# A change to a kernel

A Trainium2 kernel in Tile for eight cores. Each change is traced through the code before it is run; then its result is given, and at the end why.

## The inputs

From the reference program:

~~~python
kernel_name = 'mk_adaln_d1_jaxref_r8_66064e'
~~~

The reference program's inputs, by name, type and shape, before any split over the cores:

~~~text
L0_attn_x: bfloat16 [8, 512, 128]
L0_attn_Wq: bfloat16 [128, 128]
L0_attn_bq: bfloat16 [128]
L0_attn_Wk: bfloat16 [128, 128]
L0_attn_bk: bfloat16 [128]
L0_attn_Wv: bfloat16 [128, 128]
L0_attn_bv: bfloat16 [128]
L0_attn_Wo: bfloat16 [128, 128]
L0_attn_bo: bfloat16 [128]
L0_ffn_gamma: bfloat16 [128]
L0_ffn_beta: bfloat16 [128]
L0_ffn_Wg: bfloat16 [8, 128]
L0_ffn_bg: bfloat16 [8]
L0_ffn_W1: bfloat16 [8, 512, 128]
L0_ffn_b1: bfloat16 [8, 512]
L0_ffn_W2: bfloat16 [8, 128, 512]
L0_ffn_b2: bfloat16 [8, 128]
L0_c: bfloat16 [8, 128]
L0_wmod: bfloat16 [128, 768]
~~~

## The kernel

This version passes the check below.

~~~python
import contextlib
from concourse import mybir
F32 = mybir.dt.float32
BF = mybir.dt.bfloat16
ALU = mybir.AluOpType
ACT = mybir.ActivationFunctionType
AX = mybir.AxisListType
ET = mybir.EngineType
def input_shard_spec():
    ax = ("core_a", "core_b", "hbm")
    return {"L0_attn_x": (ax, None, None), "L0_c": (ax, None)}
def kernel(tc, ins, outs):
    nc = tc.nc
    with contextlib.ExitStack() as ctx:
        ctx.enter_context(tc.manual_schedule(engines={ET.Activation, ET.PE, ET.DVE, ET.Pool, ET.SP}))
        _body(tc, nc, ins, outs[0], ctx)
def _body(tc, nc, ins, out, ctx):
    V, S, G, T, SP = nc.vector, nc.scalar, nc.gpsimd, nc.tensor, nc.sync
    P, J, D, H, E, DF = 128, 4, 128, 16, 8, 512
    s = float((8 ** 0.5) ** (-0.25))
    cp = ctx.enter_context(tc.tile_pool(name="const", bufs=1))
    wp = ctx.enter_context(tc.tile_pool(name="work", bufs=1))
    gp = ctx.enter_context(tc.tile_pool(name="gel", bufs=7))
    ph = ctx.enter_context(tc.psum_pool(name="ph", bufs=3))
    pt = ctx.enter_context(tc.psum_pool(name="pt", bufs=2))
    py = ctx.enter_context(tc.psum_pool(name="py", bufs=3))
    def c(shape, dt, name):
        return cp.tile(shape, dt, name=name)
    def w_(shape, dt, name):
        return wp.tile(shape, dt, name=name)
    S.preload_act_table_set("natural_log_exp_and_others")
    x = c([P, J, D], BF, "x")
    SP.dma_start(out=x[:], in_=ins["L0_attn_x"][0].rearrange("(p j) d -> p j d", p=P))
    ccol = c([P, 1], BF, "ccol")
    gam = c([P, 2], BF, "gam")
    wmod = c([P, 6, D], BF, "wmod")
    wqv = c([P, 2, D], BF, "wqv")
    b1 = c([1, E * DF], BF, "b1")
    with nc.allow_non_contiguous_dma(reason="128 element columns"):
        S.dma_start(out=ccol[:], in_=ins["L0_c"].rearrange("o d -> d o"))
        S.dma_start(out=wmod[:], in_=ins["L0_wmod"].rearrange("d (k f) -> d k f", k=6))
        SP.dma_start(out=wqv[:, 0, :], in_=ins["L0_attn_Wq"][:, :])
        SP.dma_start(out=wqv[:, 1, :], in_=ins["L0_attn_Wv"][:, :])
        SP.dma_start(out=gam[:, 0:1], in_=ins["L0_ffn_gamma"].rearrange("(d o) -> d o", o=1))
        SP.dma_start(out=gam[:, 1:2], in_=ins["L0_ffn_beta"].rearrange("(d o) -> d o", o=1))
        SP.dma_start(out=b1[:], in_=ins["L0_ffn_b1"].rearrange("(o e) f -> o (e f)", o=1))
    w1t = c([P, 1, E * DF], BF, "w1t")
    SP.dma_start_transpose(out=w1t[:], in_=ins["L0_ffn_W1"].rearrange("e f d -> (e f) d"))
    wo = c([P, D], BF, "wo")
    SP.dma_start(out=wo[:], in_=ins["L0_attn_Wo"][:, :])
    bo = c([1, D], BF, "bo")
    SP.dma_start(out=bo[:], in_=ins["L0_attn_bo"][None, :])
    wg = c([E, D], BF, "wg")
    SP.dma_start(out=wg[:], in_=ins["L0_ffn_Wg"][:, :])
    bg = c([1, E], BF, "bg")
    SP.dma_start(out=bg[:], in_=ins["L0_ffn_bg"][None, :])
    b2 = c([E, D], BF, "b2")
    SP.dma_start(out=b2[:], in_=ins["L0_ffn_b2"][:, :])
    w2t = c([P, 4, E * D], BF, "w2t")
    SP.dma_start_transpose(out=w2t[:], in_=ins["L0_ffn_W2"].rearrange("e d f -> (e d) f"))
    bqv = c([P, 2, D], BF, "bqv")
    G.memset(bqv[:], 0.0)
    G.dma_start(out=bqv[0:1, 0, :], in_=ins["L0_attn_bq"][None, :])
    G.dma_start(out=bqv[0:1, 1, :], in_=ins["L0_attn_bv"][None, :])
    ident = c([P, P], BF, "ident")
    G.memset(ident[:], 0.0)
    G.affine_select(out=ident[:], in_=ident[:], compare_op=ALU.not_equal, fill=1.0, base=0,
                    pattern=[[-1, P]], channel_multiplier=1)
    drop = c([P, P], BF, "drop")
    G.affine_select(out=drop[:], in_=ident[:], compare_op=ALU.not_equal, fill=-1.0, base=-127,
                    pattern=[[0, P]], channel_multiplier=1)
    mask = c([P, H, 8], BF, "mask")
    G.memset(mask[:], s * s)
    G.affine_select(out=mask[:], in_=mask[:], compare_op=ALU.is_ge, fill=0.0, base=0,
                    pattern=[[-8, H], [0, 8]], channel_multiplier=1)
    G.affine_select(out=mask[:], in_=mask[:], compare_op=ALU.is_ge, fill=0.0, base=7,
                    pattern=[[8, H], [0, 8]], channel_multiplier=-1)
    half = c([P, 64], F32, "half")
    G.memset(half[:], -0.5)
    ones = c([P, P], BF, "ones")
    V.memset(ones[:], 1.0)
    negs = c([P, P], BF, "negs")
    V.memset(negs[:], -1.0)
    epst = c([P, 1], F32, "epst")
    V.memset(epst[:], 1e-5)
    elast = c([1, P], BF, "elast")
    V.memset(elast[:], 0.0)
    V.memset(elast[:, P - 1:P], 1.0)
    xn3 = w_([P, J, D], BF, "xn3")
    V.memset(xn3[:, :, D - 1:D], 1.0)
    def warm(n):
        dps = py.tile([P, 4, P], F32, name="dps", tag="y")
        for _ in range(n):
            T.matmul(dps[:], lhsT=ones[:], rhs=ones[:].unsqueeze(1).to_broadcast([P, 4, P]), start=True, stop=True)
    def rstd_act(var_ap, n, name):
        ln = w_([P, n], F32, name + "ln")
        S.activation(out=ln[:], in_=var_ap, func=ACT.Ln, bias=epst[:])
        r = w_([P, n], F32, name + "rs")
        S.activation(out=r[:], in_=ln[:], func=ACT.Exp, scale=-0.5)
        return r
    def rstd_of(var_ap, n, name):
        r = w_([P, n], F32, name + "rs")
        G.tensor_scalar_add(r[:], var_ap, 1e-5)
        G.tensor_tensor(out=r[:], in0=r[:], in1=half[:, 0:n], op=ALU.pow)
        return r
    st1 = w_([P, J, 6], F32, "st1")
    mv1 = w_([P, J, 2], F32, "mv1")
    xn1 = w_([P, J, D], BF, "xn1")
    h1t = w_([P, J, P], BF, "h1t")
    en = w_([P, 1], F32, "en")
    S.activation(out=en[:], in_=ccol[:], func=ACT.Exp, scale=-1.0)
    V.bn_stats(out=st1[:, 0, :], in_=x[:, 0, :])
    V.bn_stats(out=st1[:, 1, :], in_=x[:, 1, :])
    V.tensor_scalar_add(en[:], en[:], 1.0)
    V.bn_aggr(out=mv1[:, 0, :], in_=st1[:, 0, :])
    V.bn_aggr(out=mv1[:, 1, :], in_=st1[:, 1, :])
    V.reciprocal(en[:], en[:])
    V.bn_stats(out=st1[:, 2, :], in_=x[:, 2, :])
    sil = w_([P, 1], F32, "sil")
    V.tensor_tensor(out=sil[:], in0=en[:], in1=ccol[:], op=ALU.mult)
    V.bn_stats(out=st1[:, 3, :], in_=x[:, 3, :])
    shl = w_([P, 2], BF, "shl")
    V.tensor_copy(out=shl[:, 0:1], in_=sil[:])
    V.bn_aggr(out=mv1[:, 2, :], in_=st1[:, 2, :])
    V.bn_aggr(out=mv1[:, 3, :], in_=st1[:, 3, :])
    V.tensor_tensor(out=shl[:, 1:2], in0=sil[:], in1=shl[:, 0:1], op=ALU.subtract)
    r1 = [rstd_act(mv1[:, 2 * h:2 * h + 2, 1], 2, "l1%d" % h) for h in range(2)]
    warm(8)
    mcol_ps = pt.tile([P, 2], F32, name="mcol_ps", tag="t")
    for k in range(2):
        for i in range(2):
            T.matmul(mcol_ps[:, k:k + 1], lhsT=wmod[:, k, :], rhs=shl[:, i:i + 1], start=(i == 0), stop=(i == 1))
    def ln1(hf):
        h1_ps = pt.tile([P, 2, P], BF, name="h1_ps", tag="t")
        for i, j in enumerate((2 * hf, 2 * hf + 1)):
            V.tensor_scalar(out=xn1[:, j, :], in0=x[:, j, :], scalar1=mv1[:, j, 0:1], scalar2=r1[hf][:, i:i + 1],
                            op0=ALU.subtract, op1=ALU.mult)
            T.transpose(h1_ps[:, i, :], xn1[:, j, :], ident[:])
        return h1_ps
    h1a = ln1(0)
    mcol = w_([P, 2], F32, "mcol")
    V.tensor_copy(out=mcol[:, 0:1], in_=mcol_ps[:, 0:1])
    V.tensor_scalar_add(mcol[:, 1:2], mcol_ps[:, 1:2], 1.0)
    h1b = ln1(1)
    V.tensor_scalar(out=h1t[:, 0:2, :], in0=h1a[:], scalar1=mcol[:, 1:2], scalar2=mcol[:, 0:1],
                    op0=ALU.mult, op1=ALU.add)
    S.activation(out=h1t[:, 2:4, :], in_=h1b[:], func=ACT.Identity, scale=mcol[:, 1:2], bias=mcol[:, 0:1])
    q_ps = []
    for hf in range(2):
        qp = ph.tile([P, 2, 2, D], F32, name="qp", tag="h")
        q_ps.append(qp)
        T.matmul(qp[:], lhsT=ones[:], rhs=bqv[:].unsqueeze(1).to_broadcast([P, 2, 2, D]), start=True, stop=False)
    for hf in range(2):
        for i in range(2):
            T.matmul(q_ps[hf][:, i], lhsT=h1t[:, 2 * hf + i, :], rhs=wqv[:], start=False, stop=(i == 1))
    sbc = w_([P, 2, P], BF, "sbc")
    for i in range(2):
        V.tensor_copy(out=sbc[:, i, :], in_=shl[:, i:i + 1].to_broadcast([P, P]))
    gamf = c([P, 2], F32, "gamf")
    V.tensor_copy(out=gamf[:], in_=gam[:])
    R = c([P, P], BF, "R")
    V.tensor_scalar_mul(R[:], drop[:], gamf[:, 0:1])
    V.tensor_copy(out=R[:, P - 1:P], in_=gam[:, 1:2])
    w1f = c([P, E, DF], BF, "w1f")
    def fold_w1(ex):
        fp = ph.tile([P, DF], F32, name="fp", tag="h")
        T.matmul(fp[:], lhsT=R[:], rhs=w1t[:, 0, ex * DF:(ex + 1) * DF], start=True, stop=False)
        T.matmul(fp[:], lhsT=elast[:], rhs=b1[:, ex * DF:(ex + 1) * DF], start=False, stop=True)
        S.copy(out=w1f[:, ex, :], in_=fp[:])
    mrow_ps = py.tile([P, 4, D], F32, name="mrow_ps", tag="y")
    for i in range(2):
        T.matmul(mrow_ps[:], lhsT=sbc[:, i, :], rhs=wmod[:, 2:6, :], start=(i == 0), stop=(i == 1))
    warm(1)
    v = w_([P, J, D], BF, "v")
    qs = w_([P, J, H, 8], BF, "qs")
    qt = w_([P, J, P], BF, "qt")
    mneg = w_([P, 2], F32, "mneg")
    mr = c([P, 4, D], F32, "mr")
    qmax = w_([P, J, H], F32, "qmax")
    qd = w_([P, J, H, 8], F32, "qd")
    e = w_([P, J, H, 8], BF, "e")
    es = w_([P, J, H], F32, "es")
    hs = [slice(0, 2), slice(2, 4)]
    B4 = [P, 2, H, 8]
    for hf in range(2):
        q5 = q_ps[hf][:, :, 0, :].rearrange("p j (h c) -> p j h c", c=8)
        V.tensor_reduce(out=qmax[:, hs[hf]], in_=q5, axis=AX.X, op=ALU.max)
    for hf in range(2):
        q5 = q_ps[hf][:, :, 0, :].rearrange("p j (h c) -> p j h c", c=8)
        V.tensor_tensor(out=qd[:, hs[hf]], in0=q5, in1=qmax[:, hs[hf]].unsqueeze(3).to_broadcast(B4), op=ALU.subtract)
        if hf == 0:
            S.copy(out=mr[:, 0, :], in_=mrow_ps[:, 0, :])
        S.activation(out=e[:, hs[hf]], in_=qd[:, hs[hf]], func=ACT.Exp)
    for hf in range(2):
        S.copy(out=v[:, hs[hf], :], in_=q_ps[hf][:, :, 1, :])
    S.copy(out=mr[:, 1:4, :], in_=mrow_ps[:, 1:4, :])
    qsf = qs[:].rearrange("p j h c -> p j (h c)")
    V.tensor_reduce(out=es[:, hs[0]], in_=e[:, hs[0]], axis=AX.X, op=ALU.add)
    V.reciprocal(es[:, hs[0]], es[:, hs[0]])
    V.tensor_reduce(out=es[:, hs[1]], in_=e[:, hs[1]], axis=AX.X, op=ALU.add)
    V.tensor_tensor(out=qs[:, hs[0]], in0=e[:, hs[0]], in1=es[:, hs[0]].unsqueeze(3).to_broadcast(B4), op=ALU.mult)
    V.reciprocal(es[:, hs[1]], es[:, hs[1]])
    V.tensor_tensor(out=qs[:, hs[1]], in0=e[:, hs[1]], in1=es[:, hs[1]].unsqueeze(3).to_broadcast(B4), op=ALU.mult)
    fold_w1(0)
    warm(1)
    fold_w1(1)
    warm(1)
    kin_ps = py.tile([P, J, D], F32, name="kin_ps", tag="y")
    qtps = []
    for hf in range(2):
        qtp = pt.tile([P, 2, P], BF, name="qtp", tag="t")
        for i in range(2):
            T.transpose(qtp[:, i, :], qsf[:, 2 * hf + i, :], ident[:])
        V.tensor_reduce(out=mneg[:, hf:hf + 1], in_=qtp[:], axis=AX.XY, op=ALU.max)
        qtps.append(qtp)
        if hf == 0:
            fold_w1(2)
    T.matmul(kin_ps[:], lhsT=ident[:], rhs=qsf, start=True, stop=False)
    fold_w1(3)
    gt = c([P, 4, D], F32, "gt")
    gates = c([P, 2, D], F32, "gates")
    wog = c([P, D], BF, "wog")
    bog = c([P, D], BF, "bog")
    G.memset(bog[:], 0.0)
    def gate(i, k):
        g = mr[:, k, :]
        G.tensor_scalar(out=gt[:, 2 + i, :], in0=g, scalar1=0.0, scalar2=2.0, op0=ALU.is_ge, op1=ALU.mult)
        G.tensor_scalar_add(gt[:, 2 + i, :], gt[:, 2 + i, :], -1.0)
        G.tensor_tensor(out=gt[:, i, :], in0=gt[:, 2 + i, :], in1=g, op=ALU.mult)
        G.tensor_scalar_max(gt[:, i, :], gt[:, i, :], 0.25)
        G.tensor_tensor(out=gates[:, i, :], in0=gt[:, 2 + i, :], in1=gt[:, i, :], op=ALU.mult)
    gate(0, 0)
    G.tensor_tensor(out=wog[:], in0=wo[:], in1=gates[:, 0, :], op=ALU.mult)
    G.tensor_tensor(out=bog[0:1, :], in0=bo[:], in1=gates[0:1, 0, :], op=ALU.mult)
    G.tensor_scalar_add(mr[:, 2, :], mr[:, 2, :], 1.0)
    gate(1, 3)
    mbc = w_([P, P], BF, "mbc")
    V.scalar_tensor_tensor(out=mbc[:], in0=mneg[:, 0:1].to_broadcast([P, P]), scalar=mneg[:, 1:2], in1=negs[:],
                           op0=ALU.max, op1=ALU.mult)
    T.matmul(kin_ps[:], lhsT=mbc[:], rhs=ident[:].unsqueeze(1).to_broadcast([P, J, D]), start=False, stop=True)
    ek = w_([P, J, D], BF, "ek")
    S.activation(out=ek[:], in_=kin_ps[:], func=ACT.Exp, scale=s)
    for hf in range(2):
        S.copy(out=qt[:, hs[hf], :], in_=qtps[hf][:])
    warm(1)
    x1_ps = []
    for hf in range(2):
        xp = py.tile([P, 2, D], F32, name="xp", tag="y")
        x1_ps.append(xp)
        T.matmul(xp[:], lhsT=ident[:], rhs=x[:, hs[hf], :], start=True, stop=False)
        T.matmul(xp[:], lhsT=ones[:], rhs=bog[:].unsqueeze(1).to_broadcast([P, 2, D]), start=False, stop=False)
        if hf == 0:
            ct_ps = ph.tile([P, P], F32, name="ct_ps", tag="h")
            sum_ps = pt.tile([P, 1], F32, name="sum_ps", tag="t")
            for j in range(J):
                T.matmul(ct_ps[:], lhsT=v[:, j, :], rhs=ek[:, j, :], start=(j == 0), stop=(j == J - 1))
            for j in range(J):
                T.matmul(sum_ps[:], lhsT=ek[:, j, :], rhs=ones[:, 0:1], start=(j == 0), stop=(j == J - 1))
    fold_w1(4)
    ct = w_([P, P], BF, "ct")
    V.tensor_tensor(out=ct[:], in0=ct_ps[:], in1=mask[:].rearrange("p h c -> p (h c)"), op=ALU.mult)
    rk = w_([P, 1], F32, "rk")
    V.reciprocal(rk[:], sum_ps[:])
    m_ps = ph.tile([P, D], F32, name="m_ps", tag="h")
    T.matmul(m_ps[:], lhsT=ct[:], rhs=wog[:], start=True, stop=True)
    fold_w1(5)
    mm = w_([P, D], BF, "mm")
    V.tensor_scalar_mul(mm[:], m_ps[:], rk[:])
    for j in range(J):
        T.matmul(x1_ps[j // 2][:, j % 2, :], lhsT=qt[:, j, :], rhs=mm[:], start=False, stop=(j % 2 == 1))
    wgt_ps = pt.tile([P, E], BF, name="wgt_ps", tag="t")
    T.transpose(wgt_ps[:], wg[:], ident[0:E, 0:E])
    wgt = c([P, E], BF, "wgt")
    S.copy(out=wgt[:], in_=wgt_ps[:])
    wgf_ps = pt.tile([P, E], F32, name="wgf_ps", tag="t")
    T.matmul(wgf_ps[:], lhsT=R[:], rhs=wgt[:], start=True, stop=False)
    T.matmul(wgf_ps[:], lhsT=elast[:], rhs=bg[:], start=False, stop=True)
    wghl = c([P, 2, E], BF, "wghl")
    S.copy(out=wghl[:, 0, :], in_=wgf_ps[:])
    st2 = w_([P, J, 6], F32, "st2")
    mv2 = w_([P, J, 2], F32, "mv2")
    st3 = w_([P, J, 6], F32, "st3")
    mv3 = w_([P, J, 2], F32, "mv3")
    t1 = w_([P, J, D], F32, "t1")
    h2 = w_([P, J, D], F32, "h2")
    x1s = w_([P, J, D], F32, "x1s")
    xft = w_([P, J, P], BF, "xft")
    def X1(j):
        return x1_ps[j // 2][:, j % 2, :]
    def bn(j, st, mv, src):
        V.bn_stats(out=st[:, j, :], in_=src)
    def T1(j):
        V.scalar_tensor_tensor(out=t1[:, j, :], in0=X1(j), scalar=mv2[:, j, 0:1], in1=mr[:, 2, :],
                               op0=ALU.subtract, op1=ALU.mult)
    def H2(j):
        V.scalar_tensor_tensor(out=h2[:, j, :], in0=t1[:, j, :], scalar=r2[j], in1=mr[:, 1, :],
                               op0=ALU.mult, op1=ALU.add)
    def XN3(j):
        V.tensor_scalar(out=xn3[:, j, 0:D - 1], in0=h2[:, j, 0:D - 1], scalar1=mv3[:, j, 0:1],
                        scalar2=r3[j], op0=ALU.subtract, op1=ALU.mult)
    def AG(j, mv, st):
        V.bn_aggr(out=mv[:, j, :], in_=st[:, j, :])
    r2 = [None] * J
    r3 = [None] * J
    def R2(j, f):
        r = f(mv2[:, j:j + 2, 1], 2, "r2%d" % j)
        r2[j], r2[j + 1] = r[:, 0:1], r[:, 1:2]
    def R3(j, n, f):
        r = f(mv3[:, j:j + n, 1], n, "r3%d" % j)
        for k in range(n):
            r3[j + k] = r[:, k:k + 1]
    def B2(j):
        bn(j, st2, mv2, X1(j))
    def B3(j):
        bn(j, st3, mv3, h2[:, j, :])
    def XFT(j, eng=None):
        xf_ps = pt.tile([P, P], BF, name="xf_ps", tag="t")
        T.transpose(xf_ps[:], xn3[:, j, :], ident[:])
        if eng is V:
            V.tensor_copy(out=xft[:, j, :], in_=xf_ps[:])
        else:
            S.copy(out=xft[:, j, :], in_=xf_ps[:])
    B2(0)
    B2(1)
    AG(0, mv2, st2)
    AG(1, mv2, st2)
    R2(0, rstd_act)
    T1(0)
    B2(2)
    B2(3)
    S.copy(out=x1s[:, 0:2, :], in_=x1_ps[0][:])
    H2(0)
    AG(2, mv2, st2)
    B3(0)
    AG(3, mv2, st2)
    R2(2, rstd_of)
    AG(0, mv3, st3)
    R3(0, 1, rstd_act)
    S.preload_act_table(ACT.Gelu)
    fold_w1(6)
    fold_w1(7)
    S.copy(out=x1s[:, 2:4, :], in_=x1_ps[1][:])
    warm(2)
    T1(1)
    H2(1)
    XN3(0)
    B3(1)
    XFT(0, V)
    AG(1, mv3, st3)
    R3(1, 1, rstd_of)
    V.tensor_tensor(out=wghl[:, 1, :], in0=wgf_ps[:], in1=wghl[:, 0, :], op=ALU.subtract)
    w2g = c([P, 4, 2, D], BF, "w2g")
    w2v = w2t[:].rearrange("p f (e d) -> p f e d", e=E)
    late = [lambda: T1(2), lambda: H2(2), lambda: XN3(1), lambda: T1(3), lambda: H2(3)]
    later = [lambda: B3(2), lambda: B3(3), lambda: (AG(2, mv3, st3), AG(3, mv3, st3), R3(2, 2, rstd_of)),
             lambda: XN3(2), lambda: XN3(3)]
    def weave(steps, other):
        for k, st in enumerate(steps):
            st()
            if other and k % 2 == 0:
                other.pop(0)()
    w = w_([P, J, E], F32, "w")
    mine = w_([P, J, D], BF, "mine")
    def logits(j, n):
        lg = pt.tile([P, n, E], F32, name="lg_ps", tag="t")
        for i in range(n):
            for k in range(2):
                T.matmul(lg[:, i, :], lhsT=xft[:, j + i, :], rhs=wghl[:, k, :], start=(k == 0), stop=(k == 1))
        return lg
    def gating(hf, n, lg):
        h = slice(hf, hf + n)
        n3 = [P, n, E]
        t8, ld, sel, th, dn, pe = [w_(n3, F32, "%s%d" % (k, hf)) for k in ("t8", "ld", "sel", "th", "dn", "pe")]
        zs = w_([P, n, 2], F32, "zs%d" % hf)
        den = w_([P, n], F32, "den%d" % hf)
        return [
            lambda: [V.max(out=t8[:, i, :], in_=lg[:, i, :]) for i in range(n)],
            lambda: (V.tensor_tensor(out=ld[:], in0=lg[:], in1=t8[:, :, 0:1].to_broadcast(n3), op=ALU.subtract),
                     S.activation(out=th[:], in_=ld[:], func=ACT.Tanh, scale=0.5)),
            lambda: V.tensor_tensor(out=sel[:], in0=lg[:], in1=t8[:, :, 1:2].to_broadcast(n3), op=ALU.is_ge),
            lambda: V.tensor_scalar(out=dn[:], in0=th[:], scalar1=-1.0, scalar2=1.0, op0=ALU.mult, op1=ALU.add),
            lambda: V.reciprocal(dn[:], dn[:]),
            lambda: V.scalar_tensor_tensor(out=pe[:], in0=th[:], scalar=1.0, in1=dn[:], op0=ALU.add, op1=ALU.mult),
            lambda: V.tensor_reduce(out=zs[:, :, 0], in_=pe[:], axis=AX.X, op=ALU.add),
            lambda: V.tensor_tensor(out=pe[:], in0=pe[:], in1=sel[:], op=ALU.mult),
            lambda: V.tensor_reduce(out=zs[:, :, 1], in_=pe[:], axis=AX.X, op=ALU.add),
            lambda: V.scalar_tensor_tensor(out=den[:], in0=zs[:, :, 0], scalar=1e-8, in1=zs[:, :, 1], op0=ALU.mult,
                                           op1=ALU.add),
            lambda: V.reciprocal(den[:], den[:]),
            lambda: V.tensor_tensor(out=w[:, h, :], in0=pe[:], in1=den[:].unsqueeze(2).to_broadcast(n3), op=ALU.mult),
        ]
    def bias2(j, n):
        wb = w_([P, n, E], BF, "wb%d" % j)
        V.tensor_copy(out=wb[:], in_=w[:, j:j + n, :])
        wt_ps = pt.tile([E, n, P], BF, name="wt_ps", tag="t")
        for i in range(n):
            T.transpose(wt_ps[:, i, :], wb[:, i, :], ident[:])
        wt = w_([E, n, P], BF, "wt%d" % j)
        V.tensor_copy(out=wt[:], in_=wt_ps[:])
        return wt
    def bias2_add(j, n, wt):
        ab_ps = pt.tile([P, n, D], F32, name="ab_ps", tag="t")
        for i in range(n):
            T.matmul(ab_ps[:, i, :], lhsT=wt[:, i, :], rhs=b2[:], start=True, stop=True)
        V.tensor_tensor(out=h2[:, j:j + n, :], in0=ab_ps[:], in1=h2[:, j:j + n, :], op=ALU.add)
        for i in range(n):
            resid(j + i)
    gs = {}
    acc = w_([P, J, D], F32, "acc")
    def up(n):
        j, ex = divmod(n, E)
        hps = ph.tile([P, 4, P], F32, name="hps", tag="h")
        for f in range(4):
            T.matmul(hps[:, f, :], lhsT=w1f[:, ex, f * P:(f + 1) * P], rhs=xft[:, j, :], start=True, stop=True)
        gs[n] = gp.tile([P, 4, P], BF, name="g")
        S.activation(out=gs[n][:], in_=hps[:], func=ACT.Gelu)
    def down(n):
        j, ex = divmod(n, E)
        yps = py.tile([P, D], F32, name="yps", tag="y")
        for f in range(4):
            T.matmul(yps[:], lhsT=gs[n][:, f, :], rhs=w2v[:, f, ex, :] if ex < E - 2 else w2g[:, f, ex - E + 2, :],
                     start=(f == 0), stop=(f == 3))
        if ex == 0:
            V.tensor_scalar_mul(acc[:, j, :], yps[:], w[:, j, 0:1])
        else:
            dst = mine if ex == E - 1 else acc
            V.scalar_tensor_tensor(out=dst[:, j, :], in0=yps[:], scalar=w[:, j, ex:ex + 1], in1=acc[:, j, :],
                                   op0=ALU.mult, op1=ALU.add)
        if ex == E - 3:
            eng = V if j == J - 1 else G
            eng.tensor_tensor(out=acc[:, j, :], in0=acc[:, j, :], in1=gates[:, 1, :], op=ALU.mult)
            eng.tensor_tensor(out=acc[:, j, :], in0=acc[:, j, :], in1=x1s[:, j, :], op=ALU.add)
    def resid(j):
        G.tensor_tensor(out=h2[:, j, :], in0=h2[:, j, :], in1=gates[:, 1, :], op=ALU.mult)
        G.tensor_tensor(out=x1s[:, j, :], in0=x1s[:, j, :], in1=h2[:, j, :], op=ALU.add)
    N = J * E
    LOOK = 4
    every = [w_([P, 8, D], BF, "every%d" % j) for j in range(J)]
    dq = []
    def run(k):
        for _ in range(k):
            if dq:
                dq.pop(0)()
    wts = {}
    for n in range(N + LOOK):
        if n == 4:
            XFT(1)
        if n == 9:
            XFT(2)
            XFT(3)
        if n < N:
            up(n)
        if n == 0:
            weave(gating(0, 1, logits(0, 1)), late)
            dq += later
        if n == 4:
            run(9)
            dq += gating(1, 1, logits(1, 1))
        if n in (5, 6, 7):
            run(4)
        if n == 10:
            run(99)
            dq += gating(2, 2, logits(2, 2))
        if n in (11, 12, 13, 14):
            run(3)
        if n == 4:
            for k in range(2):
                G.tensor_tensor(out=w2g[:, :, k, :], in0=w2v[:, :, E - 2 + k, :],
                                in1=gates[:, 1, :].unsqueeze(1).to_broadcast([P, 4, D]), op=ALU.mult)
        for k, j, cnt in ((5, 0, 1), (12, 1, 1), (19, 2, 2)):
            if n == k:
                wts[j] = bias2(j, cnt)
            if n == k + 2:
                bias2_add(j, cnt, wts[j])
        if n >= LOOK:
            down(n - LOOK)
            if n < 6:
                run(2)
    with tc.collective(replica_groups=[list(range(8))], shared_outs=[t[:] for t in every], sems=J) as cc:
        for j in range(J):
            cc.remote_dma_broadcast_einops(every[j][:], mine[:, j, :], remote_sem=cc.sems[j], repeat="R p f -> S p R f")
            cc.wait_inc(cc.sems[j], 16, acquire=[every[j][:]])
    ov = out.rearrange("r (p j) d -> p j r d", p=P)
    for j in range(J):
        SP.dma_start(out=ov[:, j], in_=every[j][:])
~~~

## The check

Each version is built for the chip and then run in the instruction-level simulator with its race detector on. The run must end, and the outputs must be finite and agree with the reference within bounds. A version can fail by a data race, a semaphore race, a deadlock, NaN or inf, wrong values, a read of memory that it has not written, or a refusal by the build. The simulator fills memory that was never written with NaN and refuses most reads of bytes that still belong to an earlier tile. Tile gives a tile its slot at its first write; tiles of one tag take their slots in the order in which the code first writes them, while other ready work may be reordered; a deadlock over slots is found when the kernel is built. The race detector takes semaphore waits and drains, with what follows from them, as order. Queue order serves between TensorE's matmuls and transposes, except in the row-tile case below; on another engine it does not order a compute instruction's write after an earlier compute instruction's read, whatever the distance. It also counts as data races, when nothing orders them, two engines on one PSUM bank and 32-partition quadrant, reads included; two matmuls from different row tiles of one tiling mode into one bank and quadrant; and two Pool instructions in which different Q7 cores both read or both write the same 16 partitions, the cores being counted from each operand's start partition. A wait on an engine's compute instruction covers its earlier compute instructions. Most reads of SBUF or PSUM bytes last written under another tensor's name are refused, padding included.

## Change 1, to the kernel above

~~~diff
--- before.py
+++ after.py
@@ -202,9 +202,19 @@
     V.reciprocal(es[:, hs[1]], es[:, hs[1]])
     V.tensor_tensor(out=qs[:, hs[1]], in0=e[:, hs[1]], in1=es[:, hs[1]].unsqueeze(3).to_broadcast(B4), op=ALU.mult)
     fold_w1(0)
-    warm(1)
+    warm(2)
+    wgt_ps = pt.tile([P, E], BF, name="wgt_ps", tag="t")
+    T.transpose(wgt_ps[:], wg[:], ident[0:E, 0:E])
+    wgt = c([P, E], BF, "wgt")
+    S.copy(out=wgt[:], in_=wgt_ps[:])
+    wgf_ps = pt.tile([P, E], F32, name="wgf_ps", tag="t")
+    T.matmul(wgf_ps[:], lhsT=R[:], rhs=wgt[:], start=True, stop=False)
+    T.matmul(wgf_ps[:], lhsT=elast[:], rhs=bg[:], start=False, stop=True)
+    wghl = c([P, 2, E], BF, "wghl")
+    S.copy(out=wghl[:, 0, :], in_=wgf_ps[:])
+    wgf = c([P, E], F32, "wgf")
+    S.copy(out=wgf[:], in_=wgf_ps[:])
     fold_w1(1)
-    warm(1)
     kin_ps = py.tile([P, J, D], F32, name="kin_ps", tag="y")
     qtps = []
     for hf in range(2):
@@ -234,6 +244,7 @@
     G.tensor_tensor(out=bog[0:1, :], in0=bo[:], in1=gates[0:1, 0, :], op=ALU.mult)
     G.tensor_scalar_add(mr[:, 2, :], mr[:, 2, :], 1.0)
     gate(1, 3)
+    G.tensor_tensor(out=wghl[:, 1, :], in0=wgf[:], in1=wghl[:, 0, :], op=ALU.subtract)
     mbc = w_([P, P], BF, "mbc")
     V.scalar_tensor_tensor(out=mbc[:], in0=mneg[:, 0:1].to_broadcast([P, P]), scalar=mneg[:, 1:2], in1=negs[:],
                            op0=ALU.max, op1=ALU.mult)
@@ -242,7 +253,7 @@
     S.activation(out=ek[:], in_=kin_ps[:], func=ACT.Exp, scale=s)
     for hf in range(2):
         S.copy(out=qt[:, hs[hf], :], in_=qtps[hf][:])
-    warm(1)
+    warm(2)
     x1_ps = []
     for hf in range(2):
         xp = py.tile([P, 2, D], F32, name="xp", tag="y")
@@ -268,15 +279,7 @@
     V.tensor_scalar_mul(mm[:], m_ps[:], rk[:])
     for j in range(J):
         T.matmul(x1_ps[j // 2][:, j % 2, :], lhsT=qt[:, j, :], rhs=mm[:], start=False, stop=(j % 2 == 1))
-    wgt_ps = pt.tile([P, E], BF, name="wgt_ps", tag="t")
-    T.transpose(wgt_ps[:], wg[:], ident[0:E, 0:E])
-    wgt = c([P, E], BF, "wgt")
-    S.copy(out=wgt[:], in_=wgt_ps[:])
-    wgf_ps = pt.tile([P, E], F32, name="wgf_ps", tag="t")
-    T.matmul(wgf_ps[:], lhsT=R[:], rhs=wgt[:], start=True, stop=False)
-    T.matmul(wgf_ps[:], lhsT=elast[:], rhs=bg[:], start=False, stop=True)
-    wghl = c([P, 2, E], BF, "wghl")
-    S.copy(out=wghl[:, 0, :], in_=wgf_ps[:])
+    warm(2)
     st2 = w_([P, J, 6], F32, "st2")
     mv2 = w_([P, J, 2], F32, "mv2")
     st3 = w_([P, J, 6], F32, "st3")
@@ -335,12 +338,10 @@
     AG(3, mv2, st2)
     R2(2, rstd_of)
     AG(0, mv3, st3)
+    fold_w1(6)
     R3(0, 1, rstd_act)
     S.preload_act_table(ACT.Gelu)
-    fold_w1(6)
-    fold_w1(7)
-    S.copy(out=x1s[:, 2:4, :], in_=x1_ps[1][:])
-    warm(2)
+    warm(4)
     T1(1)
     H2(1)
     XN3(0)
@@ -348,16 +349,15 @@
     XFT(0, V)
     AG(1, mv3, st3)
     R3(1, 1, rstd_of)
-    V.tensor_tensor(out=wghl[:, 1, :], in0=wgf_ps[:], in1=wghl[:, 0, :], op=ALU.subtract)
     w2g = c([P, 4, 2, D], BF, "w2g")
     w2v = w2t[:].rearrange("p f (e d) -> p f e d", e=E)
-    late = [lambda: T1(2), lambda: H2(2), lambda: XN3(1), lambda: T1(3), lambda: H2(3)]
-    later = [lambda: B3(2), lambda: B3(3), lambda: (AG(2, mv3, st3), AG(3, mv3, st3), R3(2, 2, rstd_of)),
-             lambda: XN3(2), lambda: XN3(3)]
+    late = [lambda: T1(2), lambda: XN3(1)]
+    later = [lambda: T1(3), lambda: H2(2), lambda: H2(3), lambda: B3(2), lambda: B3(3),
+             lambda: (AG(2, mv3, st3), AG(3, mv3, st3), R3(2, 2, rstd_of))]
     def weave(steps, other):
         for k, st in enumerate(steps):
             st()
-            if other and k % 2 == 0:
+            if other and k in (4, 6):
                 other.pop(0)()
     w = w_([P, J, E], F32, "w")
     mine = w_([P, J, D], BF, "mine")
@@ -416,20 +416,24 @@
         S.activation(out=gs[n][:], in_=hps[:], func=ACT.Gelu)
     def down(n):
         j, ex = divmod(n, E)
+        last = j == J - 1
         yps = py.tile([P, D], F32, name="yps", tag="y")
         for f in range(4):
-            T.matmul(yps[:], lhsT=gs[n][:, f, :], rhs=w2v[:, f, ex, :] if ex < E - 2 else w2g[:, f, ex - E + 2, :],
+            T.matmul(yps[:], lhsT=gs[n][:, f, :],
+                     rhs=w2g[:, f, ex - E + 2, :] if last and ex >= E - 2 else w2v[:, f, ex, :],
                      start=(f == 0), stop=(f == 3))
         if ex == 0:
             V.tensor_scalar_mul(acc[:, j, :], yps[:], w[:, j, 0:1])
         else:
-            dst = mine if ex == E - 1 else acc
+            dst = mine if last and ex == E - 1 else acc
             V.scalar_tensor_tensor(out=dst[:, j, :], in0=yps[:], scalar=w[:, j, ex:ex + 1], in1=acc[:, j, :],
                                    op0=ALU.mult, op1=ALU.add)
-        if ex == E - 3:
-            eng = V if j == J - 1 else G
-            eng.tensor_tensor(out=acc[:, j, :], in0=acc[:, j, :], in1=gates[:, 1, :], op=ALU.mult)
-            eng.tensor_tensor(out=acc[:, j, :], in0=acc[:, j, :], in1=x1s[:, j, :], op=ALU.add)
+        if last and ex == E - 3:
+            V.tensor_tensor(out=acc[:, j, :], in0=acc[:, j, :], in1=gates[:, 1, :], op=ALU.mult)
+            V.tensor_tensor(out=acc[:, j, :], in0=acc[:, j, :], in1=x1s[:, j, :], op=ALU.add)
+        if not last and ex == E - 1:
+            G.tensor_tensor(out=acc[:, j, :], in0=acc[:, j, :], in1=gates[:, 1, :], op=ALU.mult)
+            G.tensor_tensor(out=mine[:, j, :], in0=acc[:, j, :], in1=x1s[:, j, :], op=ALU.add)
     def resid(j):
         G.tensor_tensor(out=h2[:, j, :], in0=h2[:, j, :], in1=gates[:, 1, :], op=ALU.mult)
         G.tensor_tensor(out=x1s[:, j, :], in0=x1s[:, j, :], in1=h2[:, j, :], op=ALU.add)
@@ -443,39 +447,41 @@
                 dq.pop(0)()
     wts = {}
     for n in range(N + LOOK):
-        if n == 4:
+        if n == 1:
+            fold_w1(7)
+            S.copy(out=x1s[:, 2:4, :], in_=x1_ps[1][:])
+        if n == 5:
             XFT(1)
-        if n == 9:
+        if n == 12:
             XFT(2)
             XFT(3)
         if n < N:
             up(n)
         if n == 0:
             weave(gating(0, 1, logits(0, 1)), late)
+        if n == 5:
             dq += later
-        if n == 4:
-            run(9)
+        if n == 6:
             dq += gating(1, 1, logits(1, 1))
-        if n in (5, 6, 7):
-            run(4)
-        if n == 10:
+        if n == 11:
+            dq += [lambda: XN3(2), lambda: XN3(3)]
             run(99)
+        if n == 13:
             dq += gating(2, 2, logits(2, 2))
-        if n in (11, 12, 13, 14):
-            run(3)
-        if n == 4:
+        if n == 14:
             for k in range(2):
                 G.tensor_tensor(out=w2g[:, :, k, :], in0=w2v[:, :, E - 2 + k, :],
                                 in1=gates[:, 1, :].unsqueeze(1).to_broadcast([P, 4, D]), op=ALU.mult)
-        for k, j, cnt in ((5, 0, 1), (12, 1, 1), (19, 2, 2)):
+        if n == 19:
+            run(99)
+        for k, j, cnt in ((9, 0, 1), (14, 1, 1), (22, 2, 2)):
             if n == k:
                 wts[j] = bias2(j, cnt)
             if n == k + 2:
                 bias2_add(j, cnt, wts[j])
         if n >= LOOK:
             down(n - LOOK)
-            if n < 6:
-                run(2)
+            run(3 if n < 11 else 2)
     with tc.collective(replica_groups=[list(range(8))], shared_outs=[t[:] for t in every], sems=J) as cc:
         for j in range(J):
             cc.remote_dma_broadcast_einops(every[j][:], mine[:, j, :], remote_sem=cc.sems[j], repeat="R p f -> S p R f")
~~~

### Trace

1. Hunks in order.
 (a) After `fold_w1(0)`: `warm(2)`, then the router block (`wgt_ps`, `wgt`, `wgf_ps`, `wghl`) moves up, with a new `wgf` [128,8] fp32; one `warm(1)` goes. Tags "t" (2 banks) and "y" (3 banks).
 (b) The low half `wghl[:,1,:]` moves from Vector to Pool.
 (c) `warm(2)` before the `xp` tiles, tag "y".
 (d) Router block removed after `x1_ps`; `warm(2)` there.
 (e) `fold_w1(6)` before `R3(0,...)`; `fold_w1(7)` and the second `x1s` copy leave; `warm(4)`.
 (f) The Vector subtract goes; `late`, `later` and `weave` change.
 (g) `down`: `w2g` and direct `mine` only for j=3; Pool finishes j=0..2.
 (h) Loop indices for XFT, gating, bias2, w2g and the drain of `dq`.

2. Hunk (a), first writers. `wg`, `bg` and `elast` are filled near the top. `R` is filled by `V.tensor_scalar_mul(R[:], drop[:], gamf[:, 0:1])` and the column copy, both before `fold_w1(0)`. `ident` is Pool's. Each name moved up therefore has its writer earlier in the text. `wgf` is written by `S.copy(out=wgf[:], in_=wgf_ps[:])` over all 8 columns before Pool reads it. It adds 32 bytes per partition.

3. Tag "t", two slots. The order is mcol_ps, h1a, h1b, wgt_ps, wgf_ps, qtp0, qtp1, sum_ps. Can wgt_ps get a bank? mcol_ps is read before h1b; h1a is released by the Vector write of `h1t[:, 0:2]`, h1b by Scalar's `h1t[:, 2:4]`, both above. wgt_ps is released by `S.copy(out=wgt[:]...)`, wgf_ps by the two Scalar copies. So qtp0 and qtp1 wait only on Scalar copies already queued. They are held until `S.copy(out=qt[...])`, which precedes sum_ps. No wait points forward.

4. Is there a cycle between TensorE and Scalar in the moved block? TensorE transposes, Scalar copies `wgt`, TensorE makes two matmuls, Scalar copies twice. Scalar's earlier work (`mr`, `v`, `e`, fold 0) depends on TensorE work issued earlier. The chain only runs forward. The group in wgf_ps opens with start=True, and no other group shares that bank while it is open.

5. Hunk (b). `G.tensor_tensor(out=wghl[:, 1, :], in0=wgf[:], in1=wghl[:, 0, :]...)` has three SBUF operands, which suits Pool: the Trainium skill's PSUM page says that engine cannot touch PSUM, and the copy to `wgf` exists for that. All operands start at partition 0, so each core handles its own partitions. The value is fp32 logits weight minus its bf16 rounding, as before. The first reader is `logits(0, 1)`, much later, and the Tile dependency carries it.

6. Tag "y", the tight place. Live tiles after hunk (c): xp0, xp1 and one more bank. Hunk (d)'s `warm(2)` takes the third. Hunk (e)'s `warm(4)` comes while xp0 still has a reader, `T1(1)`, and xp1 has `T1(2)`, `T1(3)` and the later copy. Does the second `dps` wait on xp0, which would block? Nothing reads the first `dps`; its release depends only on its own matmuls. Slots come from the free pool, not from a fixed rotation, so the third bank is handed over again. A strict rotation would lock here, but the described allocator is not one.

7. Same tag in the loop. At n=4 down(0) takes the third bank. At n=5 down(1) takes xp0's bank, whose last readers `T1(1)` and the `x1s[:, 0:2]` copy are past. At n=6 down(2) finds the first yps read, or xp1. xp1's last readers: `T1(2)` in the weave at n=0, the copy at n=1, `T1(3)` by `run` at n=5. None of these waits on a later TensorE instruction, so the tag closes.

8. Weave and queue by hand. Gating has 12 steps; k=4 pops `T1(2)`, k=6 pops `XN3(1)`, and `late` is empty. `XN3(1)` uses `r3[1]`, set by `R3(1,1,rstd_of)`, and `h2[1]`. XFT(1) is at n=5, after it.
 n=5: queue gets six entries; run(3): T1(3), H2(2), H2(3).
 n=6: logits(1) reads xft[1]; run(3): B3(2), B3(3), AG/R3(2).
 n=7..10: twelve gating steps in threes, so `w[:,1]` is written at n=10.
 n=11: XN3(2), XN3(3) through run(99).
 n=12: XFT(2), XFT(3), and down(8), the first reader of `w[:,1]`.
 n=13..18: run(2) six times exhausts gating(2,2); down(16) comes at n=20, after it.
 `H2(2)` finds t1[2] from the weave and `r2[2]` from `R2(2, rstd_of)`.

9. Tag "t" in the loop. The lg of gating(2,2) is taken at n=13 and last read by the `sel` step at n=14. `bias2(1,1)` at n=14 takes the other bank before that step. Its tile is freed by the Vector copy to `wt`, which waits only on transposes. No third tile comes before lg is released: `ab_ps` is at n=16. At n=9 lg(1) was finished at n=7. At n=12 the two xf_ps follow ab_ps of n=11, which Vector reads right away.

10. Folded weights. `fold_w1(7)` at n=1 precedes up(1); up(7) is its first reader. Tag "h" sees hps0, fp, hps1 in turn, all freed by Scalar in order. `x1s[:, 2:4]` is written at n=1 and next touched by resid at n=24. Fold 6 precedes `R3(0)`; its reader is up(6).

11. Hunk (g), values. For j<3 all eight experts add into `acc` with ungated `w2v`; at ex=7 Pool forms acc*gate, then adds `x1s` into `mine`. For j=3, gate and residual enter after ex=5, and ex=6,7 use `w2g`, the last into `mine`. Both equal the old sum. `w2g` is written at n=14 and first read by down(30), n=34.
 Residual timing: j=0 bias2_add at n=11 stands before down(7) in the same trip; j=1 n=16 against down(15) at n=19; j=2 n=24 against n=27; j=3 n=24 against down(29) at n=33. `h2` is overwritten only after XN3 and B3 have read it (n=11 at the latest for 2,3).

12. Order between engines: Vector's last `acc[:, j]` write and Pool's read, and Pool's two steps, are plain tile dependencies that Tile synchronises. The next j uses another slice. `mine` gets rows 0..2 from Pool and row 3 from Vector, all before the collective reads each slice. Two engines reading xp1's bank (Scalar's copy at n=1, Vector's T1) fall under Tile's bank tracking. The Pool operands start at partition 0.

13. Weighing: no certain fault was met. The riskiest new access is the `warm(4)` write while both xp banks are live; the preceding unread `dps` frees the third bank, so it closes. Second is the moved drain of `dq`, closed by w[:,1] at n=10 and w[:,2:4] at n=18 against down(8) at n=12 and down(16) at n=20. The forecast is that the version passes, with a small remainder for a slot deadlock.

Verdict before the run: it passes the check (chance of passing: 88 in 100).

### Result

The version passed the check.

## Why change 1 passed

A near version deadlocked:

~~~text
concourse.bass_interp.DeadlockException: Deadlock detected!
Tile qtp_307 (needed by I-308, InstMatmult from kernel.py::221) is waiting for a slot of tag 't' of pool 'pt' (bufs=2); all of that tag's slots are held by qtp_299, wgf_ps_289.
If the tiles on a line above must be live at the same time, raise bufs= for their tag or give some of them another tag.
Core 0, ins I-309, InstMatmult from kernel.py::221 deadlocked waiting for instruction I-308, InstMatmult from kernel.py::221 to start in instruction I-309
Core 0, ins I-310, InstTensorReduce from kernel.py::222 deadlocked waiting for instruction I-309, InstMatmult from kernel.py::221 to complete in instruction I-310
[cut]
~~~

From that version to this one:

~~~diff
--- before.py
+++ after.py
@@ -213,4 +213,6 @@
     wghl = c([P, 2, E], BF, "wghl")
     S.copy(out=wghl[:, 0, :], in_=wgf_ps[:])
+    wgf = c([P, E], F32, "wgf")
+    S.copy(out=wgf[:], in_=wgf_ps[:])
     fold_w1(1)
     kin_ps = py.tile([P, J, D], F32, name="kin_ps", tag="y")
@@ -243,6 +245,4 @@
     G.tensor_scalar_add(mr[:, 2, :], mr[:, 2, :], 1.0)
     gate(1, 3)
-    wgf = c([P, E], F32, "wgf")
-    S.copy(out=wgf[:], in_=wgf_ps[:])
     G.tensor_tensor(out=wghl[:, 1, :], in0=wgf[:], in1=wghl[:, 0, :], op=ALU.subtract)
     mbc = w_([P, P], BF, "mbc")
@@ -463,9 +463,5 @@
             dq += later
         if n == 6:
-            g1 = gating(1, 1, logits(1, 1))
-            for k in range(len(later) - 1, -1, -1):
-                g1.insert(k, later[k])
-            g1 = [z for pair in zip(g1[0:0], g1[0:0]) for z in pair] + g1
-            dq = g1
+            dq += gating(1, 1, logits(1, 1))
         if n == 11:
             dq += [lambda: XN3(2), lambda: XN3(3)]
~~~

The tight place is tag "t" of pool `pt`, which has two slots. With the block moved, the code writes `wgt_ps`, `wgf_ps`, then the two `qtp` tiles. The second `qtp` can be placed only once `wgf_ps` has had its last read.

In this version both reads, `S.copy(out=wghl[:, 0, :], in_=wgf_ps[:])` and `S.copy(out=wgf[:], in_=wgf_ps[:])`, stand before `fold_w1(1)`. They need only TensorE work issued before the `qtp` transposes.

The near version had the second copy after `gate(1, 3)`. Its message names I-308, a transpose into `qtp_307`, waiting while `qtp_299` and `wgf_ps_289` hold both slots, and I-309 waiting behind it. The other lines that differ change the queue `dq` at `n == 6`, far behind these transposes in the code, and add no tile of tag "t" before them.

The rest of the cycle is cut, but likely runs thus. The late copy stood behind `fold_w1(3)`'s `S.copy` on the Scalar queue. That copy needs `fold_w1(3)`'s matmuls, which stand behind the blocked transposes on TensorE. The other holder, `qtp_299`, is freed only by the still later `S.copy(out=qt[:, hs[hf], :], ...)`.

The rule, that a tag's tiles share its `bufs` slots and a slot frees after its last accessor, comes from Tile; the blocked slot comes from the message. The parent kernel wrote its router tiles after both `qtp` reads, so its late Vector read of `wgf_ps` did not block them.

On a chip. No chip run of this version is shown, and a pass in the simulator leaves that open.

The trace in hindsight. The forecast was right. Step 3 decided it: it listed the tag "t" tiles in order and found that "qtp0 and qtp1 wait only on Scalar copies already queued", the point on which the near version broke. Step 4 supported it.

Step 6 is false in "A strict rotation would lock here". A `warm(4)` tile forced onto xp0's bank would wait for `T1(1)`, a Vector instruction whose inputs are `x1_ps`, `mv2` and `mr`; none needs TensorE work after `warm(4)`. That would be a delay, not a cycle. So step 13 ranked the wrong access as riskiest, while the slot of `wgf_ps` was the delicate one.

The pass settles the doubt about a slot deadlock.

To carry over. When a block that allocates from a two-slot PSUM tag moves ahead of other tiles of that tag, check that each moved tile's last reader does not stand, on its engine's queue, behind work that needs a later tile which can get no slot while the moved tile is held, or behind work that needs instructions queued after that later tile's writers.
